# A change to a kernel

A Trainium2 kernel in raw Bass. Each change is traced through the code before it is run; then its result is given, and at the end why.

## The inputs

From the reference program:

~~~python
kernel_name = 'mk_conv_attn_hybrid_d4_conv_nchw1024_r4_160d8e'
~~~

The reference program's inputs, by name, type and shape:

~~~text
x: float32 [16, 256, 14, 14]
L0_conv_w1: float32 [64, 256, 1, 1]
L0_conv_b1: float32 [64]
L0_conv_g1: float32 [64]
L0_conv_be1: float32 [64]
L0_conv_w2: float32 [64, 64, 3, 3]
L0_conv_b2: float32 [64]
L0_conv_g2: float32 [64]
L0_conv_be2: float32 [64]
L0_conv_w3: float32 [256, 64, 1, 1]
L0_conv_b3: float32 [256]
L0_conv_g3: float32 [256]
L0_conv_be3: float32 [256]
L0_conv_residual_scale: float32 [1]
L1_conv_Wf: float32 [64, 256]
L1_conv_bf: float32 [64]
L1_conv_gf: float32 [64]
L1_conv_btf: float32 [64]
L1_conv_mf: float32 [64]
L1_conv_vf: float32 [64]
L1_conv_Wg: float32 [64, 256]
L1_conv_bg: float32 [64]
L1_conv_gg: float32 [64]
L1_conv_btg: float32 [64]
L1_conv_mg: float32 [64]
L1_conv_vg: float32 [64]
L1_conv_Wh: float32 [64, 256]
L1_conv_bh: float32 [64]
L1_conv_Wv: float32 [256, 64]
L1_conv_bv: float32 [256]
L2_attn_w_attn: float32 [256, 768]
L2_attn_b_attn: float32 [768]
L2_attn_w_proj: float32 [256, 256]
L2_attn_b_proj: float32 [256]
L2_ffn_norm_w: float32 [256]
L2_ffn_wq: float32 [256, 512]
L2_ffn_keys: float32 [8, 64, 2, 32]
L2_ffn_expert_down: float32 [4096, 256]
L2_ffn_expert_up: float32 [4096, 256]
L3_attn_Wq: float32 [256, 128]
L3_attn_Wk: float32 [256, 128]
L3_attn_Wv: float32 [256, 128]
L3_attn_Wout: float32 [128, 256]
L3_attn_bout: float32 [256]
L3_ffn_router_w: float32 [256, 8]
L3_ffn_w1: float32 [8, 256, 1024]
L3_ffn_b1: float32 [8, 1024]
L3_ffn_w2: float32 [8, 1024, 256]
L3_ffn_b2: float32 [8, 256]
~~~

## The kernel

This version passes the check below. Parts that the changes do not touch are left out, as marked.

~~~python
import concourse.bass as bass
from concourse import mybir
from contextlib import ExitStack
F32 = mybir.dt.float32
BF16 = mybir.dt.bfloat16
U32 = mybir.dt.uint32
ALU = mybir.AluOpType
ACT = mybir.ActivationFunctionType
LN_EXP = "natural_log_exp_and_others"
AX_X = mybir.AxisListType.X
LN_EPS, RMS_EPS = 1e-5, 1e-5
P = 128
B, C, HI, WI = 16, 256, 14, 14
HW = HI * WI
NT = B * HW
KC = C // P
TH = HW // 2
def wait(eng, semaphore, value):
    if isinstance(value, int) and value <= 0:
        return
    eng.wait_ge(semaphore, value)
def steps(eng, n, body):
    body(0)
    if n > 1:
        with eng.Fori(1, n) as i:
            body(i)
class Chain:
    def __init__(self, eng, semaphore):
        self.eng, self.sem = eng, semaphore
        self.base, self.k, self.start, self.per = 0, 0, 0, None
    def turn(self, n, units=1):
        if isinstance(n, int) and n == 0:
            self.start, self.k = self.k, 0
            self.base = self.start
        else:
# ... lines 36 to 38 left out
            self.base, self.k = self.start + n * (self.per // units), 0
# ... lines 40 to 42 left out
    def wait(self, but=0):
        self.eng.wait_ge(self.sem, self.base + self.k - but)
class Scope:
# ... lines 46 to 55 left out
    def sb(self, name, shape, dt=F32):
        return self.ctx.enter_context(self.nc.sbuf_tensor(f"{self.name}_{name}", shape, dt))
    def ps(self, name, shape=(P, 512), dt=F32):
        return self.ctx.enter_context(self.nc.psum_tensor(f"{self.name}_{name}_ps", list(shape), dt))
    def sem(self, name):
        s = self.nc.alloc_semaphore(f"{self.name}_{name}")
        self.sems.append(s)
        return s
# ... lines 64 to 67 left out
def constants(nc, S):
    ident = S.sb("ident", [P, P])
    mean_w = S.sb("mean_w", [P, P])
    filled, done = S.sem("filled"), S.sem("ident_done")
    with nc.Block() as block:
        @block.gpsimd
        def _(pool):
            nc.gpsimd.memset(ident[:, :], 0.0).then_inc(filled, 1)
            nc.gpsimd.memset(mean_w[:, :], 1.0 / C).then_inc(done, 1)
            pool.wait_ge(filled, 1)
            nc.gpsimd.affine_select(out=ident[:, :], in_=ident[:, :], compare_op=ALU.not_equal, fill=1.0,
                                    base=0, pattern=[[-1, P]], channel_multiplier=1).then_inc(done, 1)
            pool.wait_ge(done, 2)
    return ident, mean_w
def layer_norm(nc, name, x, xn, mean_w, eps, norm_w=None, rms_eps=None, copy_dram=None):
    N = 392
    var_scale = 1.0 if norm_w is None else 1.0 + rms_eps
    with Scope(nc, name) as S:
        eps_col = S.sb("eps", [P, 1])
        xs = [S.sb(f"xs{p}", [P, N]) for p in range(2)]
        sq = [S.sb(f"sq{p}", [P, KC, N]) for p in range(2)]
        ss = [S.sb(f"ss{p}", [P, N]) for p in range(2)]
        lnv = [S.sb(f"lnv{p}", [P, N]) for p in range(2)]
        rs = [S.sb(f"rs{p}", [P, N]) for p in range(2)]
        mean_ps = [S.ps(f"mean{p}") for p in range(2)]
        var_ps = [S.ps(f"var{p}") for p in range(2)]
        summed, mean_ready, centred, squared = S.sem("summed"), S.sem("mean_ready"), S.sem("centred"), S.sem("squared")
        sq_summed = S.sem("sq_summed")
        var_ready, ln_ready, rs_ready, normed = S.sem("var_ready"), S.sem("ln_ready"), S.sem("rs_ready"), S.sem("normed")
# ... lines 97 to 99 left out
        n_turns = NT // N // 2
        block = S.block()
        def tok(t, n):
            return t[:, :, bass.ds(n * N, N)] if not isinstance(n, int) else t[:, :, n * N:(n + 1) * N]
        @block.sync
        def _(sp):
# ... lines 106 to 108 left out
            if copy_dram is not None:
                def body(n):
                    sp.wait_ge(normed, n + 1)
                    sp.dma_start(copy_dram[:, :, bass.ds(n * N, N)].rearrange("k p t -> p k t"), tok(xn, n)).then_inc(stored, 16)
                steps(sp, NT // N, body)
                sp.wait_ge(stored, 16 * (NT // N))
        @block.tensor
        def _(pe):
            def mean(n, p):
                pe.wait_ge(summed, n + 1)
                wait(pe, centred, n - 1)
                nc.tensor.matmul(mean_ps[p][:, 0:N], mean_w[:, :], xs[p][:, :], start=True, stop=True).then_inc(mean_ready, 1)
            def variance(n, p):
                pe.wait_ge(sq_summed, n + 1)
                wait(pe, ln_ready, n - 1)
                nc.tensor.matmul(var_ps[p][:, 0:N], mean_w[:, :], ss[p][:, :], start=True, stop=True).then_inc(var_ready, 1)
            for p in range(2):
                mean(p, p)
            def body(i):
                for p in range(2):
                    variance(2 * i + p, p)
                    mean(2 * i + p + 2, p)
            steps(pe, n_turns - 1, body)
            for p in range(2):
                variance(NT // N - 2 + p, p)
        @block.scalar
        def _(act):
            act.preload_act_table_set(LN_EXP)
            def body(i):
# ... lines 138 to 142 left out
                for p in range(2):
                    n = 2 * i + p
                    act.wait_ge(consts, 1)
                    act.wait_ge(var_ready, n + 1)
                    nc.scalar.activation(lnv[p][:, :], var_ps[p][:, 0:N], ACT.Ln, scale=var_scale,
                                         bias=eps_col[:, 0:1]).then_inc(ln_ready, 1)
                    act.wait_ge(ln_ready, n + 1)
                    wait(act, normed, n - 1)
                    nc.scalar.activation(rs[p][:, :], lnv[p][:, :], ACT.Exp, scale=-0.5).then_inc(rs_ready, 1)
            steps(act, n_turns, body)
        @block.vector
        def _(dve):
            nc.vector.memset(eps_col[:, :], eps if norm_w is None else eps * rms_eps).then_inc(consts, 1)
            if norm_w is not None:
                dve.wait_ge(nw_loaded, 16)
            def add_halves(n, p):
                wait(dve, mean_ready, n - 1)
                xc = tok(x, n)
                nc.vector.tensor_tensor(xs[p][:, :], xc[:, 0, :], xc[:, 1, :], ALU.add).then_inc(summed, 1)
            def centre(n, p):
                dve.wait_ge(mean_ready, n + 1)
                nc.vector.tensor_tensor(tok(xn, n), tok(x, n), mean_ps[p][:, 0:N].unsqueeze(1).broadcast_to([P, KC, N]),
                                        ALU.subtract).then_inc(centred, 1)
            def add_squares(n, p):
                dve.wait_ge(squared, n + 1)
                wait(dve, var_ready, n - 1)
                nc.vector.tensor_tensor(ss[p][:, :], sq[p][:, 0, :], sq[p][:, 1, :], ALU.add).then_inc(sq_summed, 1)
            def scale(n, p):
                dve.wait_ge(rs_ready, n + 1)
                for k in range(KC):
                    xk = tok(xn, n)[:, k, :]
                    if norm_w is None:
                        ins = nc.vector.tensor_tensor(xk, xk, rs[p][:, :], ALU.mult)
                    else:
                        ins = nc.vector.scalar_tensor_tensor(xk, xk, nw[:, k:k + 1], rs[p][:, :], ALU.mult, ALU.mult)
                ins.then_inc(normed, 1)
            for p in range(2):
                add_halves(p, p)
            for p in range(2):
                centre(p, p)
            def body(i):
                for p in range(2):
                    n = 2 * i + p
                    add_halves(n + 2, p)
                    add_squares(n, p)
                for p in range(2):
                    n = 2 * i + p
                    centre(n + 2, p)
                    scale(n, p)
            steps(dve, n_turns - 1, body)
            for p in range(2):
                add_squares(NT // N - 2 + p, p)
            for p in range(2):
                scale(NT // N - 2 + p, p)
def l0_conv(nc, x_dram, w, x, ident):
# ... lines 198 to 365 stand in the diff
            def link(ins):
# ... lines 367 to 420 stand in the diff
    SCALE = MID ** -0.5
    with Scope(nc, "l1") as S:
        wn = S.sb("wn", [MID, 3, C])
        wvn = S.sb("wvn", [P, KC, MID])
        wt = S.sb("wt", [P, KC, 3, MID])
        wvt = S.sb("wvt", [MID, C])
        col = S.sb("col", [MID, 2, 5])
        bh = S.sb("bh", [MID, 1])
        bv = S.sb("bv", [P, KC])
        eps_col = S.sb("eps", [MID, 1])
        lnv, rstd = S.sb("lnv", [MID, 2]), S.sb("rstd", [MID, 2])
        scale, shift, tmp = S.sb("scale", [MID, 2]), S.sb("shift", [MID, 2]), S.sb("tmp", [MID, 2])
        xi = [S.sb(f"xi{p}", [P, KC, HW]) for p in range(2)]
        fg = [S.sb(f"fg{p}", [MID, 2, HW]) for p in range(2)]
        ht = [S.sb(f"ht{p}", [TH, 2, MID]) for p in range(2)]
        nm = [S.sb(f"nm{p}", [TH, 2]) for p in range(2)]
        ex = [S.sb(f"ex{p}", [TH, 2, HW]) for p in range(2)]
        total = [S.sb(f"total{p}", [TH, 2]) for p in range(2)]
        inv = [S.sb(f"inv{p}", [TH, 2]) for p in range(2)]
        pn = [S.sb(f"pn{p}", [TH, 2, HW]) for p in range(2)]
        pt = [S.sb(f"pt{p}", [TH, 2, HW]) for p in range(2)]
        z = [S.sb(f"z{p}", [MID, HW]) for p in range(2)]
        a_ps = [S.ps(f"a{p}") for p in range(2)]
        s_ps = [S.ps(f"s{p}") for p in range(2)]
        h_ps, pt_ps = S.ps("h"), [S.ps(f"pt{p}") for p in range(2)]
        z_ps = S.ps("z")
        w_in, consts, w_turned, w_ready = S.sem("w_in"), S.sem("consts"), S.sem("w_turned"), S.sem("w_ready")
        ln_ready, rstd_ready, aff_ready, link_s = S.sem("ln_ready"), S.sem("rstd_ready"), S.sem("aff_ready"), S.sem("link")
        xi_in = [S.sem(f"xi_in{p}") for p in range(2)]
        fg_done, h_done, fg_ready, h_ready = S.sem("fg_done"), S.sem("h_done"), S.sem("fg_ready"), S.sem("h_ready")
        s_done, max_done, exp_done, inv_done, pn_ready = S.sem("s_done"), S.sem("max_done"), S.sem("exp_done"), S.sem("inv_done"), S.sem("pn_ready")
        t_done, pt_ready, z_done, z_ready, o_done, x_done = S.sem("t_done"), S.sem("pt_ready"), S.sem("z_done"), S.sem("z_ready"), S.sem("o_done"), S.sem("x_done")
        N_W = 4 + 10 + 2
        block = S.block()
        def image(t, n):
            return t[:, :, bass.ds(n * HW, HW)]
        def pairs(eng, body):
            def both(i):
                for p in range(2):
                    body(2 * i + p, p)
            steps(eng, B // 2, both)
        def loop(eng, both):
            both(0, False)
            with eng.Fori(1, B // 2 - 1) as i:
                both(i, False)
            both(B // 2 - 1, True)
        @block.sync
        def _(sp):
            for j, v in enumerate(("Wf", "Wg", "Wh")):
                sp.dma_start(wn[:, j, :], w[v]).then_inc(w_in, 16)
            sp.dma_start(wvn[:, :, :], w["Wv"].rearrange("(k p) c -> p k c", p=P)).then_inc(w_in, 16)
            for j, s in enumerate("fg"):
                for n, v in enumerate(("b", "g", "bt", "m", "v")):
                    sp.dma_start(col[:, j, n:n + 1], w[v + s].rearrange("(p a) -> p a", a=1)).then_inc(w_in, 16)
            sp.dma_start(bh[:, :], w["bh"].rearrange("(p a) -> p a", a=1)).then_inc(w_in, 16)
            sp.dma_start(bv[:, :], w["bv"].rearrange("(k p) -> p k", p=P), allow_slow_non_contiguous=True).then_inc(w_in, 16)
# ... lines 477 to 481 left out
        def _(pool):
            nc.gpsimd.memset(eps_col[:, :], EPS).then_inc(consts, 1)
        @block.tensor
        def _(pe):
            pe.wait_ge(w_in, 16 * N_W)
            for j in range(3):
                for k in range(KC):
                    mm = nc.tensor.transpose(a_ps[0][:, (3 * k + j) * MID:(3 * k + j + 1) * MID], wn[:, j, k * P:(k + 1) * P], ident[0:MID, 0:MID])
            for k in range(KC):
                mm = nc.tensor.transpose(a_ps[1][0:MID, k * P:(k + 1) * P], wvn[:, k, :], ident[:, :])
            mm.then_inc(w_turned, 1)
            pe.wait_ge(w_ready, 1)
# ... lines 494 to 514 left out
            def turn(n, p):
                pe.wait_ge(pn_ready, n + 1)
                wait(pe, pt_ready, n - 1)
                for t in range(2):
                    for u in range(2):
                        mm = nc.tensor.transpose(pt_ps[p][0:TH, u * HW + t * TH:u * HW + (t + 1) * TH], pn[p][:, t, u * TH:(u + 1) * TH],
                                                 ident[0:TH, 0:TH])
# ... lines 522 to 545 left out
        def _(act):
            act.preload_act_table_set(LN_EXP)
            act.wait_ge(w_in, 16 * N_W)
            act.wait_ge(consts, 1)
            nc.scalar.activation(lnv[:, :], col[:, :, 4], ACT.Ln, bias=eps_col[:, 0:1]).then_inc(ln_ready, 1)
            act.wait_ge(ln_ready, 1)
            nc.scalar.activation(rstd[:, :], lnv[:, :], ACT.Exp, scale=-0.5).then_inc(rstd_ready, 1)
            act.wait_ge(aff_ready, 1)
            def inputs_out(n, p):
                act.wait_ge(fg_done, n + 1)
                wait(act, s_done, n - 1)
                for j in range(2):
                    ins = nc.scalar.activation(fg[p][:, j, :], a_ps[p][0:MID, j * HW:(j + 1) * HW], ACT.Relu,
                                               scale=scale[:, j:j + 1], bias=shift[:, j:j + 1])
                ins.then_inc(fg_ready, 1)
            def mixed_out(n, p):
                act.wait_ge(h_done, n - p + 2)
                wait(act, z_done, n - 1)
                nc.scalar.activation(ht[p][:, :, :], h_ps[0:TH, 2 * p * MID:(2 * p + 2) * MID].rearrange("q (t m) -> q t m", t=2),
                                     ACT.Copy).then_inc(h_ready, 1)
# ... lines 566 to 568 left out
            def both(i, last):
                for p in range(2):
# ... lines 571 to 573 left out
                    for t in range(2):
                        ins = nc.scalar.activation(ex[p][:, t, :], s_ps[p][0:TH, t * HW:(t + 1) * HW], ACT.Exp, scale=SCALE,
                                                   bias=nm[p][:, t:t + 1], accum_out=total[p][:, t:t + 1])
# ... lines 577 to 580 left out
                for p in range(2):
# ... lines 582 to 584 left out
                    nc.scalar.activation(pt[p][:, :, :], pt_ps[p][0:TH, 0:2 * HW].rearrange("p (u t) -> p u t", u=2), ACT.Copy).then_inc(pt_ready, 1)
                for p in range(2):
# ... lines 587 to 589 left out
                    nc.scalar.activation(z[p][:, :], z_ps[0:MID, 0:HW], ACT.Identity, bias=bh[:, 0:1]).then_inc(z_ready, 1)
# ... lines 591 to 595 left out
        def _(dve):
            dve.wait_ge(w_turned, 1)
            nc.vector.tensor_copy(wt[:, :, :, :], a_ps[0][:, 0:KC * 3 * MID].rearrange("p (k j m) -> p k j m", k=KC, j=3))
            nc.vector.tensor_copy(wvt[:, :], a_ps[1][0:MID, 0:C]).then_inc(w_ready, 1)
            dve.wait_ge(w_in, 16 * N_W)
            dve.wait_ge(rstd_ready, 1)
            nc.vector.tensor_tensor(scale[:, :], col[:, :, 1], rstd[:, :], ALU.mult).then_inc(link_s, 1)
            nc.vector.tensor_tensor(tmp[:, :], col[:, :, 0], col[:, :, 3], ALU.subtract).then_inc(link_s, 1)
            dve.wait_ge(link_s, 2)
            nc.vector.tensor_tensor(tmp[:, :], tmp[:, :], scale[:, :], ALU.mult).then_inc(link_s, 1)
            dve.wait_ge(link_s, 3)
            nc.vector.tensor_tensor(shift[:, :], tmp[:, :], col[:, :, 2], ALU.add).then_inc(aff_ready, 1)
            def both(i):
                for p in range(2):
# ... lines 610 to 613 left out
                    nc.vector.tensor_scalar(nm[p][:, :], inv[p][:, :], -SCALE, None, ALU.mult).then_inc(max_done, 1)
# ... lines 615 to 631 left out
def attention(nc, name, x, xn, ident, heads, causal, q_scale, out_scale, load_w, w_out, b_qkv, b_out):
    D = 16
# ... lines 634 to 636 left out
    HR = 32
# ... lines 638 to 644 left out
    rows = [(0, 0, 1), (1, 1, 2)] if causal else [(0, 0, 2), (1, 2, 2)]
    with Scope(nc, name) as S:
# ... lines 647 to 670 left out
        w_in, c_in, consts, masked = S.sem("w_in"), S.sem("c_in"), S.sem("consts"), S.sem("masked")
# ... lines 672 to 708 left out
        def _(sp):
            load_w(sp, w_qkv, w_in)
            sp.wait_ge(w_cleared, 1)
            for j in range(P // HR):
                sp.dma_start(w_o[j * HR:j * HR + D, :, :], w_out.rearrange("(g j d) c -> j d g c", j=P // HR, d=D)[j]).then_inc(w_in, 16)
# ... lines 714 to 719 left out
            def stack(n, p):
# ... lines 721 to 723 left out
                for s in range(2):
                    sp.wait_ge(dumped[s], 16 * (n + 1))
                    for g, pair in enumerate(PAIRS):
                        for m in range(MT):
                            sp.dma_start(stacks[p][s][g * D:(g + 1) * D, m * GH:(m + 1) * GH, :],
                                         pieces_dram[s][pair[s], :, m, :].rearrange("(h d) t -> d h t", d=D)).then_inc(stacked[s], 16)
# ... lines 730 to 743 left out
        def _(pool):
# ... lines 745 to 748 left out
            nc.gpsimd.tensor_copy(ident_b[:, :], ident[0:TH, 0:TH]).then_inc(consts, 1)
# ... lines 750 to 752 left out
            nc.gpsimd.affine_select(out=pick_sum[:, :], in_=pick_sum[:, :], compare_op=ALU.not_equal, fill=1.0,
                                    base=-D, pattern=[[-HR, P // HR], [0, HR]], channel_multiplier=1).then_inc(consts, 1)
            nc.gpsimd.affine_select(out=mask_b[:, :, :], in_=mask_b[:, :, :], compare_op=ALU.is_ge, fill=1e30,
                                    base=0, pattern=[[0, 2], [-1, TH]], channel_multiplier=1).then_inc(consts, 1)
        @block.tensor
        def _(pe):
# ... lines 759 to 824 left out
            pe.wait_ge(w_in, 16 * (n_w + P // HR))
# ... lines 826 to 858 left out
            pe.wait_ge(x_done, B - 1)
# ... lines 860 to 863 left out
        def _(act):
            act.preload_act_table_set(LN_EXP)
            def projected(n, s):
                act.wait_ge((q_done, k_done)[s], n + 1)
                wait(act, cut[s], n)
                scale = (-q_scale, 1.0)[s]
                for m in range(MT):
                    if b_qkv is not None:
                        ins = nc.scalar.activation(full[s][:, m, :], io_ps[:, m * HW:(m + 1) * HW], ACT.Identity, scale=scale,
                                                   bias=(bq, bk)[s][:, m:m + 1])
# ... lines 874 to 883 left out
            def outputs_out(n, p, b):
                act.wait_ge(pv_done, n * heads + 8 * (b + 1))
                wait(act, proj_done, n)
                nc.scalar.activation(o[:, b, :], out_bank(p, b)[:, 0:2 * HW], ACT.Copy).then_inc(o_out, 1)
            def log_sums(n, b):
                act.wait_ge(spread, OB * n + b + 1)
                wait(act, rinv_ready, n)
                nc.scalar.activation(lns[:, b, :], io_ps[:, 0:2 * HW], ACT.Ln).then_inc(ln_done, 1)
            def inverse_sums(n):
                act.wait_ge(ln_done, OB * (n + 1))
                wait(act, o_ready, n)
                nc.scalar.activation(rinv[:, :, :], lns[:, :, :], ACT.Exp, scale=-1.0).then_inc(rinv_ready, 1)
            def turned_out(n, h):
                act.wait_ge(t_done, n * heads + h + 1)
                wait(act, pv_done, n * heads + h - 3)
                nc.scalar.activation(pt[h % 4][:, :], pt_ps[h % 2][0:TH, 0:SW], ACT.Copy).then_inc(pt_ready[h % 2], 1)
# ... lines 900 to 938 left out
        def _(dve):
            chain = Chain(dve, own)
            def cut_up(n, s):
# ... lines 942 to 949 left out
                last = nc.vector.tensor_tensor(pieces[s][:, 2, :, :], rest[:, :, :], pieces[s][:, 1, :, :], ALU.subtract)
# ... lines 951 to 963 left out
            def normalize(n):
                dve.wait_ge(rinv_ready, n + 1)
                nc.vector.scalar_tensor_tensor(o[:, :, :], o[:, :, :], out_scale, rinv[:, :, :], ALU.mult, ALU.mult).then_inc(o_ready, 1)
# ... lines 967 to 973 left out
            if b_qkv is not None:
                nc.vector.tensor_scalar(bq[:, :], bq[:, :], -q_scale, None, ALU.mult).then_inc(bias_scaled, 1)
# ... lines 976 to 998 left out
def l2_weights(w_attn):
    def load(sp, w_qkv, w_in):
        if sp is None:
            return 1
        sp.dma_start(w_qkv[:, :, :], w_attn.rearrange("(k p) n -> p k n", p=P)).then_inc(w_in, 16)
# ... lines 1004 to 1012 left out
def peer_ffn(nc, x, xn_dram, w, ident):
    NH, NK, DK, TOP = 8, 64, 32, 16
# ... lines 1015 to 1017 left out
    NTILE = 2
# ... lines 1019 to 1021 left out
    J = 32
# ... lines 1023 to 1029 left out
    with Scope(nc, "peer") as S:
# ... lines 1031 to 1061 left out
        w_in, d_in, w_turned = S.sem("w_in"), S.sem("d_in"), S.sem("w_turned")
# ... lines 1063 to 1070 left out
        pad = S.sb("pad", [1, 1 + NTILE])
        block = S.block()
        NPAIR = J // 2
# ... lines 1074 to 1108 left out
        def _(pool):
# ... lines 1110 to 1116 left out
            def chunk(n, p, last):
                for hb in range(LATE, NHB):
                    for q in range(4):
                        pool.wait_ge(m_copied, 4 * (NHB - LATE) * n + 4 * (hb - LATE) + q + 1)
                        ts = slice(hb * HT + q * GT, hb * HT + (q + 1) * GT)
                        nc.gpsimd.tensor_tensor(g[:, :, ts], g[:, :, ts], m_copy[q % 2].rearrange("p (t j) -> p j t", j=J),
                                                ALU.mult).then_inc(g_done_late, 1)
            chunks(pool, chunk)
        @block.tensor
        def _(pe):
# ... lines 1127 to 1206 left out
            def chunk(n, p, last):
                hidden(n, p, range(EARLY))
                for t in range(NTILE):
                    turn(n, t)
                hidden(n, p, range(EARLY, NPAIR))
                if not last:
                    queries(n + 1, 1 - p)
                for hb in range(NHB):
                    scatter(n, hb)
                    if hb < NTILE and not last:
                        scores(n + 1, hb)
                experts_out(n)
            chunks(pe, chunk)
        @block.scalar
        def _(act):
# ... lines 1222 to 1244 left out
            def chunk(n, p, last):
                wait(act, out_done, n)
                hidden_out(n, range(EARLY))
                for t in range(NTILE):
                    act.wait_ge(tr_done, NTILE * n + t + 1)
                    ts = slice(t * TT, (t + 1) * TT)
                    if t == 0:
                        wait(act, oh_ready, NHB * n)
                    nc.scalar.activation(wh_t[:, ts], tr_ps[:, 2 * TT:3 * TT], ACT.Copy)
                    nc.scalar.activation(a_t[:, ts], tr_ps[:, 0:TT], ACT.Copy)
                    nc.scalar.activation(b_t[:, ts], tr_ps[:, TT:2 * TT], ACT.Copy).then_inc(tr_ready, 1)
                hidden_out(n, range(EARLY, NPAIR))
                if not last:
                    query_out(n + 1)
                    for t in range(NTILE):
                        score_out(n + 1, t)
                for k in range(4 * (NHB - LATE)):
                    act.wait_ge(m_done, 4 * NHB * n + 4 * LATE + k + 1)
                    wait(act, g_done_late, 4 * (NHB - LATE) * n + k - 1)
                    nc.scalar.activation(m_copy[k % 2], x_ps[k % 4][:, 0:GT * J], ACT.Copy).then_inc(m_copied, 1)
            chunks(act, chunk)
        @block.vector
        def _(dve):
            dve.wait_ge(w_turned, 1)
            dve.wait_ge(iota_done, TOP + 3)
            for q in range(4):
                rows = slice(32 * q, 32 * q + 32)
# ... lines 1272 to 1322 left out
            def make_codes(n):
# ... lines 1324 to 1390 left out
                row, column = (codes[:, c, :].rearrange("t (h k) -> t k h", k=TOP) for c in range(2))
# ... lines 1392 to 1424 left out
            def chunk(n, p, last):
                if p == 0:
                    chain.turn(n, 2)
                low_weights(n, 0)
                one_hots(n, 0)
                low_weights(n, 1)
                for hb in range(NHB - 1):
                    one_hots(n, hb + 1)
                    if hb < LATE:
                        weigh(n, hb)
                if not last:
                    for t in range(NTILE):
                        top_halves(n + 1, t)
                    make_codes(n + 1)
                dve.wait_ge(out_done, n + 1)
                xs = x[:, :, bass.ds(n * CT, CT)]
                nc.vector.tensor_tensor(xs, xs, out_ps[:, 0:KC * CT].rearrange("p (k t) -> p k t", k=KC), ALU.add).then_inc(x_done, 1)
            chunks(dve, chunk)
def moe_ffn(nc, x, xn, y_dram, w, ident):
    E, F = 8, 1024
    CAP = NT // E
    TT = 112
    NTILES = NT // TT
    Q = 4
    QT = Q * TT
    KF = F // P
    ST = CAP // 4
    IMGS = 4
    with Scope(nc, "moe") as S:
# ... lines 1454 to 1458 left out
        logits, rows = S.sb("logits", [TT, NTILES, E]), S.sb("rows", [TT, NTILES, C])
# ... lines 1460 to 1466 left out
        before = [S.sb(f"before{p}", [TT, NTILES, E]) for p in range(2)]
# ... lines 1468 to 1470 left out
        w1 = [S.sb(f"w1_{p}", [P, KC, F]) for p in range(2)]
        w2 = [S.sb(f"w2_{p}", [P, KF, C]) for p in range(2)]
        b1_rows, b1, b2 = S.sb("b1_rows", [E * KF, P]), S.sb("b1", [P, E * KF]), S.sb("b2", [ST, E, C])
# ... lines 1474 to 1482 left out
        w_in = [S.sem(f"w_in{p}") for p in range(2)]
# ... lines 1484 to 1538 left out
        def _(pool):
# ... lines 1540 to 1546 left out
            nc.gpsimd.affine_select(out=tri[:, :], in_=ones[:, :], compare_op=ALU.is_ge, fill=0.0,
                                    base=0, pattern=[[1, TT]], channel_multiplier=-1).then_inc(consts, 1)
# ... lines 1549 to 1653 left out
        def _(dve):
# ... lines 1655 to 1685 left out
            d, src = 1, 0
            while d < NTILES:
# ... lines 1688 to 1691 left out
                d, src = 2 * d, 1 - src
# ... lines 1693 to 1748 left out
def network(nc, w, y_dram):
    with Scope(nc, "net") as S:
        ident, mean_w = constants(nc, S)
# ... lines 1752 to 1788 left out
~~~

## The check

Each version is built for the chip and then run in the instruction-level simulator with its race detector on. The run must end, and the outputs must be finite and agree with the reference within bounds. A version can fail by a data race, a semaphore race, a deadlock, NaN or inf, wrong values, a read of memory that it has not written, or a refusal by the build. The simulator fills memory that was never written with NaN and refuses most reads of bytes that still belong to an earlier tile.

## Change 1, to the kernel above

~~~diff
--- before.py
+++ after.py
@@ -198,168 +198,185 @@
     MID = 64
     IPC = 2
     NCH = B // IPC
+    NPAIR = NCH // 2
     N = IPC * HW
-    PW = WI + 2
+    RW = WI + 1
+    IMG = (HI + 2) * RW
+    NW = HI * RW
     EPS = 1e-5
-    N_COL = 16
+    N_COL = 18
+    ORDER = [c + NPAIR * h for c in range(NPAIR) for h in range(2)]
+    TILES = [(c, k, h) for c in range(NPAIR) for k in range(KC) for h in range(2)]
+    HELD = 8
     with Scope(nc, "l0") as S:
-        w1n, w3n = S.sb("w1n", [MID, C]), S.sb("w3n", [P, KC, MID])
+        w1n = S.sb("w1n", [MID, C])
+        w3n = S.sb("w3n", [P, KC, 2, MID])
         w2n = S.sb("w2n", [MID, 9 * MID])
         w2r = S.sb("w2r", [MID, 9, MID])
         w1t = S.sb("w1t", [P, KC, P])
-        w2t = S.sb("w2t", [P, 3, P])
-        w2s = S.sb("w2s", [MID, 3, P])
-        w3t = S.sb("w3t", [MID, C])
+        w2t = S.sb("w2t", [P, 3, MID])
+        w2s = S.sb("w2s", [P, 3, MID])
+        w3t = S.sb("w3t", [P, C])
+        half_sum = S.sb("half_sum", [P, P])
         bias1, gam1, bet1 = S.sb("b1", [P, 1]), S.sb("g1", [P, 1]), S.sb("be1", [P, 1])
         bias2, gam2, bet2 = S.sb("b2", [P, 1]), S.sb("g2", [P, 1]), S.sb("be2", [P, 1])
         bias3, gam3, bet3 = S.sb("b3", [P, KC]), S.sb("g3", [P, KC]), S.sb("be3", [P, KC])
         rsc = S.sb("rsc", [P, 5])
         eps_col = S.sb("eps", [P, 1])
-        y1 = S.sb("y1", [P, NT])
-        ypad = S.sb("ypad", [P, B, PW, PW])
-        y2 = S.sb("y2", [MID, NT])
-        y3 = S.sb("y3", [P, KC, NT])
-        stats = S.sb("stats", [P, 4, NCH, 6])
+        ypad = S.sb("ypad", [P, B * IMG + 64])
+        lin = [S.sb(f"lin{p}", [P, N]) for p in range(2)]
+        y2 = S.sb("y2", [P, NPAIR, N])
+        y3 = S.sb("y3", [P, len(TILES), N])
+        stats = S.sb("stats", [P, NCH, 6])
+        stats2 = S.sb("stats2", [P, NPAIR, 6])
+        stats3 = S.sb("stats3", [P, KC, NCH, 6])
         mv = S.sb("mv", [P, 4, 2])
+        half_mv = S.sb("half_mv", [P, 2])
+        dev = S.sb("dev", [P, 1])
         lnv, rstd = S.sb("lnv", [P, 4]), S.sb("rstd", [P, 4])
-        scale, shift, mscale = S.sb("scale", [P, 4]), S.sb("shift", [P, 4]), S.sb("mscale", [P, 4])
+        scale, shift, off = S.sb("scale", [P, 4]), S.sb("shift", [P, 4]), S.sb("off", [P, 4])
         scale3, shift3 = S.sb("scale3", [P, KC]), S.sb("shift3", [P, KC])
-        wps = [S.ps(f"w{p}") for p in range(2)]
-        cps = [S.ps(f"c{p}") for p in range(4)]
+        cps = [S.ps(f"c{p}") for p in range(8)]
         col_in = S.sem("col_in")
-        w_in, x_in = S.sem("w_in"), [S.sem(f"x_in{c}") for c in range(NCH)]
-        w_turned, w_ready, cleared = S.sem("w_turned"), S.sem("w_ready"), S.sem("cleared")
+        w_in, x_in = [S.sem(f"w_in{j}") for j in range(3)], [S.sem(f"x_in{c}") for c in range(NCH)]
+        w1_turned, w3_turned, w2_turned, w2_ordered = S.sem("w1_turned"), S.sem("w3_turned"), S.sem("w2_turned"), S.sem("w2_ordered")
+        w1_ready, w3_ready, w2_ready = S.sem("w1_ready"), S.sem("w3_ready"), S.sem("w2_ready")
+        cleared, half_made = S.sem("cleared"), S.sem("half_made")
         conv1_done, conv2_done, conv3_done = S.sem("conv1_done"), S.sem("conv2_done"), S.sem("conv3_done")
-        y1_ready, y2_ready, y3_ready = S.sem("y1_ready"), S.sem("y2_ready"), S.sem("y3_ready")
         var_ready, ln_ready, rstd_ready, aff_ready = S.sem("var_ready"), S.sem("ln_ready"), S.sem("rstd_ready"), S.sem("aff_ready")
-        padded, act2_done, sum_done, res_done = S.sem("padded"), S.sem("act2_done"), S.sem("sum_done"), S.sem("res_done")
-        soft_in, w2_ordered, dve_link = S.sem("soft_in"), S.sem("w2_ordered"), S.sem("dve_link")
+        padded_low, padded_high, act2_done = S.sem("padded_low"), S.sem("padded_high"), S.sem("act2_done")
+        y3_out, sum_done, res_done = S.sem("y3_out"), S.sem("sum_done"), S.sem("res_done")
+        soft_in, dve_link, half_in, halved = S.sem("soft_in"), S.sem("dve_link"), S.sem("half_in"), S.sem("halved")
         block = S.block()
-        HALF = [slice(0, MID), slice(MID, P)]
-        def chunk(t, c):
-            return t[:, bass.ds(c * N, N)]
+        LOW, HIGH = slice(0, MID), slice(MID, P)
+        def bank3(i):
+            return cps[(i + 4) % 8]
+        def x_tile(i):
+            c, k, h = TILES[i]
+            at = (NPAIR * h + c) * N
+            return x[:, k, at:at + N]
+        def padded_rows(c):
+            return ypad[:, c * IPC * IMG:(c + 1) * IPC * IMG].rearrange("p (b r w) -> p b r w", b=IPC, w=RW)
+        def window(c, at):
+            return ypad[:, c * IPC * IMG + at:(c + 1) * IPC * IMG + at].rearrange("p (b r) -> p b r", b=IPC)[:, :, 0:NW]
+        def load_x(eng, k):
+            for c in ORDER:
+                eng.dma_start(x[:, k, c * N:(c + 1) * N].rearrange("p (b t) -> p b t", b=IPC),
+                              x_dram[c * IPC:(c + 1) * IPC, k * P:(k + 1) * P].rearrange("b p t -> p b t")).then_inc(x_in[c], 16)
         @block.sync
         def _(sp):
-            sp.dma_start(w1n[:, :], w["w1"].rearrange("o c h w -> o (c h w)")).then_inc(w_in, 16)
-            sp.dma_start(w2n[:, :], w["w2"].rearrange("o i h w -> o (i h w)")).then_inc(w_in, 16)
-            sp.dma_start(w3n[:, :, :], w["w3"].rearrange("(k o) c h w -> o k (c h w)", k=KC)).then_inc(w_in, 16)
-            for c in range(NCH):
-                for k in range(KC):
-                    sp.dma_start(x[:, k, c * N:(c + 1) * N].rearrange("p (b t) -> p b t", b=IPC),
-                                 x_dram[c * IPC:(c + 1) * IPC, k * P:(k + 1) * P].rearrange("b p t -> p b t")).then_inc(x_in[c], 16)
+            sp.dma_start(w1n[:, :], w["w1"].rearrange("o c h w -> o (c h w)")).then_inc(w_in[0], 16)
+            load_x(sp, 0)
+            sp.dma_start(w2n[:, :], w["w2"].rearrange("o i h w -> o (i h w)")).then_inc(w_in[1], 16)
+            for d in range(2):
+                sp.dma_start(w3n[:, :, d, :], w["w3"].rearrange("(k o) c h w -> o k (c h w)", k=KC)).then_inc(w_in[2], 16)
         @block.gpsimd
         def _(pool):
+            nc.gpsimd.memset(half_sum[:, :], 0.0).then_inc(half_in, 1)
+            nc.gpsimd.memset(eps_col[:, :], EPS).then_inc(cleared, 1)
+            nc.gpsimd.memset(w2s[:, :, :], 0.0).then_inc(cleared, 1)
+            nc.gpsimd.memset(ypad[:, :], 0.0).then_inc(cleared, 1)
+            for d in (0, MID, -MID):
+                pool.wait_ge(half_in, {0: 1, MID: 2, -MID: 3}[d])
+                nc.gpsimd.affine_select(out=half_sum[:, :], in_=half_sum[:, :], compare_op=ALU.not_equal, fill=0.5,
+                                        base=d, pattern=[[-1, P]], channel_multiplier=1).then_inc(half_in, 1)
             def column(dst, src):
                 pool.dma_start(dst, src.rearrange("(p a) -> p a", a=1)).then_inc(col_in, 16)
-            for dst, v in ((bias1, "b1"), (gam1, "g1"), (bet1, "be1")):
-                for h in HALF:
+            for dst, v in ((bias1, "b1"), (gam1, "g1"), (bet1, "be1"), (bias2, "b2"), (gam2, "g2"), (bet2, "be2")):
+                for h in (LOW, HIGH):
                     column(dst[h, 0:1], w[v])
-            for dst, v in ((bias2, "b2"), (gam2, "g2"), (bet2, "be2")):
-                column(dst[0:MID, 0:1], w[v])
             for dst, v in ((bias3, "b3"), (gam3, "g3"), (bet3, "be3")):
                 for k in range(KC):
                     column(dst[:, k:k + 1], w[v][k * P:(k + 1) * P])
             pool.dma_start(rsc[:, 0:1], w["residual_scale"].partition_broadcast(P)).then_inc(col_in, 16)
-            nc.gpsimd.memset(eps_col[:, :], EPS).then_inc(cleared, 1)
-            nc.gpsimd.memset(ypad[:, :, :, :], 0.0).then_inc(cleared, 1)
         @block.tensor
         def _(pe):
-            pe.wait_ge(w_in, 16 * 3)
+            pe.wait_ge(w_in[0], 16)
             for k in range(KC):
-                for h in range(2):
-                    nc.tensor.transpose(wps[0][:, (2 * k + h) * MID:(2 * k + h + 1) * MID], w1n[:, k * P:(k + 1) * P],
-                                        ident[0:MID, 0:MID])
-            for k in range(KC):
-                mm = nc.tensor.transpose(wps[0][0:MID, 256 + k * P:256 + (k + 1) * P], w3n[:, k, :], ident[:, :])
-            mm.then_inc(w_turned, 1)
-            pe.wait_ge(w2_ordered, 1)
-            for ky in range(3):
-                nc.tensor.transpose(wps[1][:, ky * MID:(ky + 1) * MID], w2r[:, 3 * ky:3 * ky + 2, :].rearrange("o t i -> o (t i)"), ident[0:MID, 0:MID])
-            for ky in range(3):
-                mm = nc.tensor.transpose(wps[1][0:MID, (3 + ky) * MID:(4 + ky) * MID], w2r[:, 3 * ky + 2, :], ident[0:MID, 0:MID])
-            mm.then_inc(w_turned, 1)
-            pe.wait_ge(w_ready, 1)
-            for c in range(NCH):
+                mm = nc.tensor.transpose(cps[7][:, k * MID:(k + 1) * MID], w1n[:, k * P:(k + 1) * P], ident[0:MID, 0:MID])
+            mm.then_inc(w1_turned, 1)
+            pe.wait_ge(w1_ready, 1)
+            for j, c in enumerate(ORDER):
+                if j == NCH - 1:
+                    pe.wait_ge(w3_ready, 1)
+                    pe.wait_ge(w2_ready, 1)
                 pe.wait_ge(x_in[c], 32)
-                wait(pe, y1_ready, c - 3)
                 for k in range(KC):
-                    mm = nc.tensor.matmul(cps[c % 4][:, 0:N], w1t[:, k, :], x[:, k, c * N:(c + 1) * N],
-                                          start=(k == 0), stop=(k == KC - 1))
+                    mm = nc.tensor.matmul(cps[c][:, 0:N], w1t[:, k, :], x[:, k, c * N:(c + 1) * N], start=(k == 0), stop=(k == KC - 1))
                 mm.then_inc(conv1_done, 1)
-            pe.wait_ge(w_ready, 2)
-            pe.wait_ge(y1_ready, NCH)
-            def conv2(i):
-                for p in range(2):
-                    c = 2 * i + p
-                    pe.wait_ge(padded, c + 1)
-                    wait(pe, y2_ready, c - 1)
-                    src = ypad[:, bass.ds(c * IPC, IPC), :, :]
-                    out = cps[p][:, 0:N].rearrange("o (b h w) -> o b h w", b=IPC, h=HI)
+                if j == 3:
+                    pe.wait_ge(w_in[1], 16)
+                    pe.wait_ge(w2_ordered, 1)
                     for ky in range(3):
-                        nc.tensor.matmul(out, w2t[:, ky, :], src[:, :, ky:ky + HI, 0:WI], start=(ky == 0), stop=False)
-                        mm = nc.tensor.matmul(out, w2s[:, ky, :], src[0:MID, :, ky:ky + HI, 2:2 + WI], start=False, stop=(ky == 2))
-                    mm.then_inc(conv2_done, 1)
-            steps(pe, NCH // 2, conv2)
-            pe.wait_ge(y2_ready, NCH)
-            def conv3(i):
-                for p in range(2):
-                    c = 2 * i + p
-                    pe.wait_ge(act2_done, c + 1)
-                    wait(pe, y3_ready, 2 * c - 2)
+                        nc.tensor.transpose(cps[7][:, ky * MID:(ky + 1) * MID], w2r[:, 3 * ky:3 * ky + 2, :].rearrange("o t i -> o (t i)"),
+                                            ident[0:MID, 0:MID])
+                    for ky in range(3):
+                        mm = nc.tensor.transpose(cps[7][0:MID, (3 + ky) * MID:(4 + ky) * MID], w2r[:, 3 * ky + 2, :], ident[0:MID, 0:MID])
+                    mm.then_inc(w2_turned, 1)
+                if j == 5:
+                    pe.wait_ge(w_in[2], 32)
+                    pe.wait_ge(w2_ready, 1)
                     for k in range(KC):
-                        nc.tensor.matmul(cps[2 * p + k][:, 0:N], w3t[:, k * P:(k + 1) * P], chunk(y2, c),
-                                         start=True, stop=True).then_inc(conv3_done, 1)
-            steps(pe, NCH // 2, conv3)
+                        mm = nc.tensor.transpose(cps[7][:, k * P:(k + 1) * P], w3n[:, k, :, :].rearrange("o d i -> o (d i)"), ident[:, :])
+                    mm.then_inc(w3_turned, 1)
+            for c in range(NPAIR):
+                pe.wait_ge(padded_low, 2 * c + 2)
+                pe.wait_ge(padded_high, 2 * c + 2)
+                for j in range(6):
+                    ky, pair = j % 3, j < 3
+                    for h, rows in enumerate((LOW, HIGH)):
+                        out = cps[c][rows, 0:IPC * NW].rearrange("o (b r) -> o b r", b=IPC)
+                        mm = nc.tensor.matmul(out, (w2t if pair else w2s)[:, ky, :], window(c + NPAIR * h, ky * RW + (0 if pair else 2)),
+                                              start=(j == 0), stop=(j == 5))
+                mm.then_inc(conv2_done, 1)
+            pe.wait_ge(half_in, 4)
+            pe.wait_ge(var_ready, 2)
+            nc.tensor.matmul(cps[4][:, 0:2], half_sum[:, :], half_mv[:, :], start=True, stop=True).then_inc(halved, 1)
+            for i, (c, k, h) in enumerate(TILES):
+                pe.wait_ge(act2_done, c + 1)
+                if i == 0:
+                    pe.wait_ge(var_ready, 3)
+                if 4 <= i < 8:
+                    pe.wait_ge(act2_done, i - 3)
+                if i >= 8:
+                    pe.wait_ge(y3_out, i - 7)
+                rows = (LOW, HIGH)[h]
+                nc.tensor.matmul(bank3(i)[:, 0:N], w3t[rows, k * P:(k + 1) * P], y2[rows, c, :], start=True, stop=True).then_inc(conv3_done, 1)
         @block.scalar
         def _(act):
             act.preload_act_table_set(LN_EXP)
-            act.wait_ge(col_in, 16 * N_COL)
-            act.wait_ge(cleared, 2)
+            load_x(act, 1)
+            act.wait_ge(cleared, 3)
+            def rstd_of(n, s, var_at):
+                act.wait_ge(var_ready, var_at)
+                nc.scalar.activation(lnv[:, s], mv[:, s, 1], ACT.Ln, bias=eps_col[:, 0:1]).then_inc(ln_ready, 1)
+                act.wait_ge(ln_ready, n + 1)
+                nc.scalar.activation(rstd[:, s], lnv[:, s], ACT.Exp, scale=-0.5).then_inc(rstd_ready, 1)
+                act.wait_ge(aff_ready, n + 1)
+            rstd_of(0, slice(0, 1), 1)
+            for j, c in enumerate(ORDER):
+                dst = padded_rows(c)[LOW, :, 1:1 + HI, 1:1 + WI]
+                nc.scalar.activation(dst, cps[c][LOW, 0:N].rearrange("p (b h w) -> p b h w", b=IPC, h=HI),
+                                     ACT.Relu, scale=scale[LOW, 0:1], bias=shift[LOW, 0:1]).then_inc(padded_low, 1)
+            act.wait_ge(col_in, 16 * N_COL + 16)
             nc.scalar.activation(rsc[:, 1:2], rsc[:, 0:1], ACT.Abs).then_inc(soft_in, 1)
             act.wait_ge(soft_in, 1)
             nc.scalar.activation(rsc[:, 2:3], rsc[:, 1:2], ACT.Exp, scale=-1.0).then_inc(soft_in, 1)
             act.wait_ge(soft_in, 2)
             nc.scalar.activation(rsc[:, 3:4], rsc[:, 2:3], ACT.Ln, bias=1.0).then_inc(soft_in, 1)
-            for c in range(NCH):
-                act.wait_ge(conv1_done, c + 1)
-                nc.scalar.activation(y1[:, c * N:(c + 1) * N], cps[c % 4][:, 0:N], ACT.Identity, bias=bias1[:, 0:1]).then_inc(y1_ready, 1)
-            def rstd_of(n, s, h):
-                act.wait_ge(var_ready, n + 1)
-                nc.scalar.activation(lnv[0:h, s], mv[0:h, s, 1], ACT.Ln, bias=eps_col[0:h, 0:1]).then_inc(ln_ready, 1)
-                act.wait_ge(ln_ready, n + 1)
-                nc.scalar.activation(rstd[0:h, s], lnv[0:h, s], ACT.Exp, scale=-0.5).then_inc(rstd_ready, 1)
-                act.wait_ge(aff_ready, n + 1)
-            rstd_of(0, slice(0, 1), P)
-            def pad(c):
-                for h, off in ((0, 1), (1, 0)):
-                    dst = ypad[HALF[h], bass.ds(c * IPC, IPC), 1:1 + HI, off:off + WI]
-                    ins = nc.scalar.activation(dst, chunk(y1, c)[HALF[h], :].rearrange("p (b h w) -> p b h w", b=IPC, h=HI),
-                                               ACT.Relu, scale=scale[HALF[h], 0:1], bias=shift[HALF[h], 0:1])
-                ins.then_inc(padded, 1)
-            steps(act, NCH, pad)
-            def out2(i):
-                for p in range(2):
-                    c = 2 * i + p
-                    act.wait_ge(conv2_done, c + 1)
-                    nc.scalar.activation(chunk(y2, c), cps[p][0:MID, 0:N], ACT.Identity, bias=bias2[0:MID, 0:1]).then_inc(y2_ready, 1)
-            steps(act, NCH // 2, out2)
-            rstd_of(1, slice(1, 2), MID)
-            def relu2(c):
-                nc.scalar.activation(chunk(y2, c), chunk(y2, c), ACT.Relu, scale=scale[0:MID, 1:2], bias=shift[0:MID, 1:2]).then_inc(act2_done, 1)
-            steps(act, NCH, relu2)
-            def out3(i):
-                for p in range(2):
-                    c = 2 * i + p
-                    for k in range(KC):
-                        act.wait_ge(conv3_done, 2 * c + k + 1)
-                        nc.scalar.activation(chunk(y3[:, k, :], c), cps[2 * p + k][:, 0:N], ACT.Identity, bias=bias3[:, k:k + 1]).then_inc(y3_ready, 1)
-            steps(act, NCH // 2, out3)
-            rstd_of(2, slice(2, 4), P)
-            def relu3(c):
-                act.wait_ge(sum_done, c + 1)
-                for k in range(KC):
-                    nc.scalar.activation(chunk(x[:, k, :], c), chunk(y3[:, k, :], c), ACT.Relu, bias=shift3[:, k:k + 1]).then_inc(res_done, 1)
-            steps(act, NCH, relu3)
+            rstd_of(1, slice(1, 2), 3)
+            for c in range(NPAIR):
+                nc.scalar.activation(y2[:, c, :].rearrange("p (r w) -> p r w", w=WI),
+                                     cps[c][:, 0:IPC * NW].rearrange("p (r w) -> p r w", w=RW)[:, :, 0:WI],
+                                     ACT.Relu, scale=scale[:, 1:2], bias=shift[:, 1:2]).then_inc(act2_done, 1)
+            for i in range(HELD):
+                act.wait_ge(conv3_done, i + 1)
+                nc.scalar.activation(y3[:, i, :], bank3(i)[:, 0:N], ACT.Copy).then_inc(y3_out, 1)
+            rstd_of(2, slice(2, 4), 4)
+            for i, (c, k, h) in enumerate(TILES):
+                act.wait_ge(sum_done, i + 1)
+                nc.scalar.activation(x_tile(i), y3[:, i, :], ACT.Relu, bias=shift3[:, k:k + 1]).then_inc(res_done, 1)
+            act.wait_ge(res_done, len(TILES))
         @block.vector
         def _(dve):
             links = [0]
@@ -367,54 +384,77 @@
                 links[0] += 1
                 ins.then_inc(dve_link, 1)
                 dve.wait_ge(dve_link, links[0])
-            dve.wait_ge(w_in, 16 * 3)
-            dve.wait_ge(col_in, 16 * N_COL)
+            dve.wait_ge(w1_turned, 1)
+            nc.vector.tensor_copy(w1t[:, :, :].rearrange("p k (d m) -> p k d m", d=2),
+                                  cps[7][:, 0:KC * MID].rearrange("p (k m) -> p k m", k=KC).unsqueeze(2).broadcast_to([P, KC, 2, MID])).then_inc(w1_ready, 1)
+            dve.wait_ge(w_in[1], 16)
             nc.vector.tensor_copy(w2r[:, :, :], w2n[:, :].rearrange("o (i t) -> o t i", t=9)).then_inc(w2_ordered, 1)
-            dve.wait_ge(w_turned, 1)
-            nc.vector.tensor_copy(w1t[:, :, :], wps[0][:, 0:256].rearrange("p (k m) -> p k m", k=KC))
-            nc.vector.tensor_copy(w3t[:, :], wps[0][0:MID, 256:512]).then_inc(w_ready, 1)
-            dve.wait_ge(w_turned, 2)
-            for h in HALF:
-                nc.vector.tensor_copy(w2t[:, :, h], wps[1][:, 0:3 * MID].rearrange("p (y m) -> p y m", y=3))
-                ins = nc.vector.tensor_copy(w2s[:, :, h], wps[1][0:MID, 3 * MID:6 * MID].rearrange("p (y m) -> p y m", y=3))
-            ins.then_inc(w_ready, 1)
-            def affine(n, s, h, g, b):
+            def centre(s, b, mean):
+                link(nc.vector.tensor_tensor(off[:, s], mean, b[:, :], ALU.add))
+                link(nc.vector.tensor_tensor(off[:, s], b[:, :], off[:, s], ALU.subtract))
+            def affine(n, s, g, b):
                 dve.wait_ge(rstd_ready, n + 1)
-                link(nc.vector.tensor_tensor(scale[0:h, s], g[0:h, :], rstd[0:h, s], ALU.mult))
-                link(nc.vector.tensor_tensor(mscale[0:h, s], mv[0:h, s, 0], scale[0:h, s], ALU.mult))
-                return nc.vector.tensor_tensor(shift[0:h, s], b[0:h, :], mscale[0:h, s], ALU.subtract)
-            for c in range(NCH):
-                dve.wait_ge(y1_ready, c + 1)
-                ins = nc.vector.bn_stats(stats[:, 0, c, :], y1[:, c * N:(c + 1) * N])
+                link(nc.vector.tensor_tensor(scale[:, s], g[:, :], rstd[:, s], ALU.mult))
+                link(nc.vector.tensor_tensor(shift[:, s], off[:, s], scale[:, s], ALU.mult))
+                return nc.vector.tensor_tensor(shift[:, s], b[:, :], shift[:, s], ALU.add)
+            for j, c in enumerate(ORDER):
+                dve.wait_ge(conv1_done, j + 1)
+                ins = nc.vector.bn_stats(stats[:, c, :], cps[c][:, 0:N])
+                if j == 4:
+                    dve.wait_ge(w2_turned, 1)
+                    dve.wait_ge(cleared, 2)
+                    nc.vector.tensor_copy(w2t[:, :, :], cps[7][:, 0:3 * MID].rearrange("p (y m) -> p y m", y=3))
+                    nc.vector.tensor_copy(w2s[LOW, :, :], cps[7][LOW, 3 * MID:6 * MID].rearrange("p (y m) -> p y m", y=3)).then_inc(w2_ready, 1)
+                if j == 5:
+                    dve.wait_ge(w3_turned, 1)
+                    nc.vector.tensor_copy(w3t[:, :], cps[7][:, 0:C]).then_inc(w3_ready, 1)
             link(ins)
-            nc.vector.bn_aggr(mv[:, 0, :], stats[:, 0, :, :]).then_inc(var_ready, 1)
-            affine(0, slice(0, 1), P, gam1, bet1).then_inc(aff_ready, 1)
-            for c in range(NCH):
-                dve.wait_ge(y2_ready, c + 1)
-                ins = nc.vector.bn_stats(stats[0:MID, 1, c, :], y2[:, c * N:(c + 1) * N])
+            link(nc.vector.bn_aggr(mv[:, 0, :], stats[:, :, :]))
+            nc.vector.memset(dev[:, :], 0.0).then_inc(var_ready, 1)
+            dve.wait_ge(col_in, 16 * N_COL + 16)
+            centre(slice(0, 1), bias1, mv[:, 0:1, 0])
+            affine(0, slice(0, 1), gam1, bet1).then_inc(aff_ready, 1)
+            dve.wait_ge(aff_ready, 1)
+            dve.wait_ge(cleared, 3)
+            for j, c in enumerate(ORDER):
+                p = j % 2
+                link(nc.vector.tensor_scalar(lin[p][HIGH, :], cps[c][HIGH, 0:N], scale[HIGH, 0:1], shift[HIGH, 0:1], ALU.mult, ALU.add))
+                nc.vector.tensor_scalar(padded_rows(c)[HIGH, :, 1:1 + HI, 0:WI], lin[p][HIGH, :].rearrange("p (b h w) -> p b h w", b=IPC, h=HI),
+                                        0.0, None, ALU.max).then_inc(padded_high, 1)
+            for c in range(NPAIR):
+                dve.wait_ge(conv2_done, c + 1)
+                ins = nc.vector.bn_stats(stats2[:, c, :], cps[c][:, 0:IPC * NW].rearrange("p (r w) -> p r w", w=RW)[:, :, 0:WI])
             link(ins)
-            nc.vector.bn_aggr(mv[0:MID, 1, :], stats[0:MID, 1, :, :]).then_inc(var_ready, 1)
-            affine(1, slice(1, 2), MID, gam2, bet2).then_inc(aff_ready, 1)
-            for c in range(NCH):
-                for k in range(KC):
-                    dve.wait_ge(y3_ready, 2 * c + k + 1)
-                    ins = nc.vector.bn_stats(stats[:, 2 + k, c, :], y3[:, k, c * N:(c + 1) * N])
+            nc.vector.bn_aggr(half_mv[:, :], stats2[:, :, :]).then_inc(var_ready, 1)
+            dve.wait_ge(var_ready, 2)
+            dve.wait_ge(halved, 1)
+            link(nc.vector.tensor_copy(mv[:, 1, :], cps[4][:, 0:2]))
+            link(nc.vector.tensor_tensor(dev[:, :], half_mv[:, 0:1], mv[:, 1, 0:1], ALU.subtract))
+            link(nc.vector.tensor_tensor(dev[:, :], dev[:, :], dev[:, :], ALU.mult))
+            nc.vector.tensor_tensor(mv[:, 1, 1:2], mv[:, 1, 1:2], dev[:, :], ALU.add).then_inc(var_ready, 1)
+            centre(slice(1, 2), bias2, mv[:, 1:2, 0])
+            affine(1, slice(1, 2), gam2, bet2).then_inc(aff_ready, 1)
+            for i, (c, k, h) in enumerate(TILES):
+                if i < HELD:
+                    dve.wait_ge(y3_out, i + 1)
+                else:
+                    dve.wait_ge(conv3_done, i + 1)
+                ins = nc.vector.bn_stats(stats3[:, k, NPAIR * h + c, :], y3[:, i, :] if i < HELD else bank3(i)[:, 0:N])
             link(ins)
             for k in range(KC):
-                ins = nc.vector.bn_aggr(mv[:, 2 + k, :], stats[:, 2 + k, :, :])
+                ins = nc.vector.bn_aggr(mv[:, 2 + k, :], stats3[:, k, :, :])
             ins.then_inc(var_ready, 1)
-            link(affine(2, slice(2, 4), P, gam3, bet3))
+            dve.wait_ge(var_ready, 4)
+            centre(slice(2, 4), bias3, mv[:, 2:4, 0])
+            link(affine(2, slice(2, 4), gam3, bet3))
             dve.wait_ge(soft_in, 3)
             link(nc.vector.scalar_tensor_tensor(rsc[:, 4:5], rsc[:, 0:1], 0.0, rsc[:, 3:4], ALU.max, ALU.add))
             nc.vector.tensor_scalar(scale3[:, :], scale[:, 2:4], rsc[:, 4:5], None, ALU.mult)
             nc.vector.tensor_scalar(shift3[:, :], shift[:, 2:4], rsc[:, 4:5], None, ALU.mult).then_inc(aff_ready, 1)
             dve.wait_ge(aff_ready, 3)
-            def residual(c):
-                for k in range(KC):
-                    ins = nc.vector.scalar_tensor_tensor(chunk(y3[:, k, :], c), chunk(y3[:, k, :], c), scale3[:, k:k + 1],
-                                                         chunk(x[:, k, :], c), ALU.mult, ALU.add)
-                ins.then_inc(sum_done, 1)
-            steps(dve, NCH, residual)
+            for i, (c, k, h) in enumerate(TILES):
+                src = y3[:, i, :] if i < HELD else bank3(i)[:, 0:N]
+                nc.vector.scalar_tensor_tensor(y3[:, i, :], src, scale3[:, k:k + 1], x_tile(i), ALU.mult, ALU.add).then_inc(sum_done, 1)
 def l1_attention(nc, x, w, ident):
     MID = 64
     EPS = 1e-5
~~~

### Trace

**Step 1. Inventory of the diff.**
- Constants: NPAIR=4, RW=15, IMG=240, NW=210, N_COL=18, ORDER=[0,4,1,5,2,6,3,7], 16 TILES (c,k,h), HELD=8.
- Buffers: w3n, w2t, w2s, w3t, ypad, y2, y3 and the stats change shape. half_sum, lin, half_mv, dev and off are new; y1 and mscale go. wps goes and cps grows to 8 banks.
- Semaphores: w_in becomes three, readiness and padding are split, and half_in, halved and y3_out are new.
- sync/ACT: x is loaded half from each queue. Pool: half_sum, zeroed w2s and ypad, 19 column DMAs.
- PE: transposes in cps[7], conv1 into bank c, conv2 for chunk pairs, a 2-column matmul, conv3 over TILES.
- ACT and DVE: batch-norm chains, padding and residual are rewritten.

**Step 2. Space.** Eight 2 KiB banks fill PSUM exactly. In SBUF ypad is (3840+64)*4 = 15616 B against 16384. y1 (12544 B) goes and y2 is 6272 B against 12544. lin adds 3136 B. The total falls.

**Step 3. DMA counts.** `x_in[c]` gets 16 from SP and 16 from ACT; PE waits for 32, the full sum. w_in[2] gets two DMAs, waited at 32. col_in: 6 vectors × 2 halves = 12, plus 3 × 2 = 6, plus rsc = 19. The waits use `16 * N_COL + 16` = 304 = 16·19.

**Step 4. Is bank 7 reused too early?** w1 transposes fill columns 0..127, DVE copies them and gives w1_ready. PE passes that before conv1. At j=3 it needs w2_ordered, given by DVE early, then writes columns 0..383. DVE at j=4 needs conv1_done 5, which PE issues after those transposes, then copies and gives w2_ready. PE at j=5 waits for it and turns w3. DVE at j=5 copies and gives w3_ready. At j=7 (c=7) PE waits for w3_ready and w2_ready before conv1 writes bank 7. No cycle and no early overwrite.

**Step 5. Weights.** The w1t copy broadcasts [P,KC,1,64] over d=2, so conv1 yields the same 64 channels in both halves. w2t rows are (tap, input) for kx=0,1. w2s LOW is kx=2 and HIGH is zero, the copy ordered after its memset by `dve.wait_ge(cleared, 2)` (eps, then w2s, on one Pool queue). w3n holds two copies, so the transpose gives w3 in LOW and HIGH of w3t.

**Step 6. Does the 15-wide row convolve correctly?** LOW stores pixel w at r·15+1+w, HIGH at r·15+w, so HIGH[i]=LOW[i+1]. Output (y,x) reads LOW at (y+ky)·15+x, kx=0; HIGH at the same index, kx=1; LOW at +2, kx=2. For x=13, +2 lands on column 0 of the next row, zero. Output 208 with ky=2 reads 208+32=240, row 0 of the next image, zero. The highest index is 209+32=241, used only by discarded column 14. For chunk 7 the slice ends at 3840+32=3872 ≤ 3904, inside the memset. These overlapping reads touch row 0, while padding writes begin at index 15, so no unfinished bytes are met.

**Step 7. Padding.** ACT reads LOW of cps[c] while DVE reads HIGH of the same bank. Could that collide? The Trainium skill, on PSUM, states that different quadrants of one bank may be accessed together; 0-63 and 64-127 share none. ACT follows var_ready 1, after all conv1 and statistics. ypad's memset is covered by cleared 3 on both engines. lin[p] is linked before its read; its reuse two trips later sits behind another link on the same queue.

**Step 8. conv2.** PE waits for both padded counts at 2c+2: at c=0, ORDER entries 0 and 4; at c=3, all eight. That frees bank c as well. Two groups are open in one bank, LOW and HIGH. The PSUM page of the Trainium skill puts the zero region at bank × written quadrants, so j=0 of HIGH does not clear LOW. Size 420 ≤ 512, start partitions 0 and 64.

**Step 9. Merged statistics.** stats2 reads [P,28,14], 392 values, skipping junk column 14. Is a two-dimensional free pattern legal for bn_stats with six outputs? The Trainium skill does not say; the datapath streams an access pattern and 392 is the same count as the other calls. This stays a residual risk. half_sum: p−i+d=0 for d=0, 64, −64 gives 0.5 at i≡p mod 64, each select waiting for the last. The matmul averages means and variances; adding (m_half−mean)² gives the correct pooled variance. Bank 4 was released by padded count 8; half_mv is released by var_ready 2.

**Step 10. Counter values.** var_ready: memset after linked bn_aggr 1, half bn_aggr 2, corrected variance 3, final bn_aggr 4. ACT waits for 1, 3, 4. aff_ready: 1, 2, then shift3 gives 3, since `link(affine(2...))` uses dve_link. The shift is (b−(mean+b))·scale+beta, right for an unbiased convolution. Every dependent tiny operation is linked.

**Step 11. conv3 banks.** Tile 0 uses bank 4 after var_ready 3, after DVE's copy of cps[4]. Tiles 4..7 use banks 0..3 with act2_done ≥ 1..4, after ACT's read; DVE's read precedes var_ready 2. Tile 8 reuses bank 4 after y3_out 1; tile 15 reuses bank 3 after y3_out 8. DVE reads y3 for tiles 0..7 and banks only for 8..15, so it never meets ACT there. y2 index c is covered by act2_done c+1. Row tiles 0 and 64 alternate by tile, and a bank always sees the same h. ACT can drain tiles 0..7 without needing tiles 8+, so there is no cycle.

**Step 12. Residual.** x_tile places h=1 at chunk 4+c, matching y2 HIGH. Each STT has at most one PSUM input. ACT overwrites x only after sum_done i+1 and has passed aff_ready 3 for shift3. The final wait for 16 on res_done matches 16 increments.

**Step 13. Weighing.** No race, wrong index or cycle was found. The riskiest access is conv2 reusing banks 0..3 and reading ypad; `pe.wait_ge(padded_low, 2 * c + 2)` with its high twin closes it. The remaining doubt is builder acceptance of the strided bn_stats. The forecast is a pass.

Verdict before the run: it passes the check (chance of passing: 85 in 100).

### Result

The version passed the check. It also gave the right result on a Trainium2 chip.

## Why change 1 passed

A near version failed with a data race:

~~~text
PsumBankConflict: PSUM bank conflict (core 0): Activation READ(l0_c4_ps) and the earlier DVE READ(l0_c4_ps) both use PSUM bank 4, partitions 0-31, and nothing orders them: the earlier instruction is DVE instruction #51 and engine Activation is only synchronized with DVE instructions through #50.
Prior Instruction I-472 : DVE BNStats wait:S[l0_conv3_done]>=1 out=[dt.float32@l0_stats3_set:[[96, 128], [1, 6]]] in=[dt.float32@l0_c4_ps_set:[[512, 128], [1, 392]]]  update:S[l0_stats3_done]++1
[cut]
~~~

From that version to this one:

~~~diff
--- before.py
+++ after.py
@@ -246,5 +246,5 @@
         var_ready, ln_ready, rstd_ready, aff_ready = S.sem("var_ready"), S.sem("ln_ready"), S.sem("rstd_ready"), S.sem("aff_ready")
         padded_low, padded_high, act2_done = S.sem("padded_low"), S.sem("padded_high"), S.sem("act2_done")
-        stats3_done, y3_out, sum_done, res_done = S.sem("stats3_done"), S.sem("y3_out"), S.sem("sum_done"), S.sem("res_done")
+        y3_out, sum_done, res_done = S.sem("y3_out"), S.sem("sum_done"), S.sem("res_done")
         soft_in, dve_link, half_in, halved = S.sem("soft_in"), S.sem("dve_link"), S.sem("half_in"), S.sem("halved")
         block = S.block()
@@ -340,5 +340,4 @@
                     pe.wait_ge(act2_done, i - 3)
                 if i >= 8:
-                    pe.wait_ge(stats3_done, i - 7)
                     pe.wait_ge(y3_out, i - 7)
                 rows = (LOW, HIGH)[h]
@@ -437,8 +436,10 @@
             affine(1, slice(1, 2), gam2, bet2).then_inc(aff_ready, 1)
             for i, (c, k, h) in enumerate(TILES):
-                dve.wait_ge(conv3_done, i + 1)
-                ins = nc.vector.bn_stats(stats3[:, k, NPAIR * h + c, :], bank3(i)[:, 0:N])
-                ins.then_inc(stats3_done, 1)
-            dve.wait_ge(stats3_done, len(TILES))
+                if i < HELD:
+                    dve.wait_ge(y3_out, i + 1)
+                else:
+                    dve.wait_ge(conv3_done, i + 1)
+                ins = nc.vector.bn_stats(stats3[:, k, NPAIR * h + c, :], y3[:, i, :] if i < HELD else bank3(i)[:, 0:N])
+            link(ins)
             for k in range(KC):
                 ins = nc.vector.bn_aggr(mv[:, 2 + k, :], stats3[:, k, :, :])
~~~

The easiest place to break was batch-norm 3 on conv3's output. For the first eight tiles (HELD = 8), ACT copies the bank to SBUF with `nc.scalar.activation(y3[:, i, :], bank3(i)[:, 0:N], ACT.Copy)`, while DVE needs statistics of the same values.

In the near version DVE waited only for `conv3_done` and ran `bn_stats` on `bank3(i)[:, 0:N]`. Both engines were released by the same matmul and nothing ordered them. The message names exactly this pair: the ACT read and the DVE BNStats read of `l0_c4_ps`, bank 4, which is tile 0. Its `stats3_done` held back only PE and the later `bn_aggr`, never ACT. The Trainium skill, on PSUM, says that two engines reading one bank and quadrant at once collide, reads against reads included.

In this version DVE waits `dve.wait_ge(y3_out, i + 1)` and reads `y3[:, i, :]` for `i < HELD`, so only ACT reads those banks. For tiles 8 to 15 ACT copies nothing, and DVE alone reads the bank. PE's reuse of a bank needs only `pe.wait_ge(y3_out, i - 7)`, because the bank's sole reader is then ACT.

The trace in hindsight. The forecast was right. Step 11 decided it: DVE reads y3 for tiles 0 to 7 and banks only for 8 to 15, so it never meets ACT there, and `y3_out` covers each bank's reuse. Step 13 ranked conv2's bank reuse as riskiest, while the near run shows the conv3 reads were the fragile place; the trace had still closed them. The pass settles step 9's doubt: the build accepts `bn_stats` on the pattern of 28 rows of 14, and the chip result was right.

To carry over. When a copy by ACT and statistics by DVE both consume a matmul's PSUM bank, check that they are ordered with each other, or that one reads the SBUF copy behind the other's semaphore; a shared wait on the matmul does not order two reads.
